# A change to a kernel

A Trainium2 kernel in raw Bass. Each change is traced through the code before it is run; then its result is given, and at the end why.

## The inputs

From the reference program:

~~~python
kernel_name = 'mk_perceiver_d1_seqx_r4_88d1f6'
~~~

The reference program's inputs, by name, type and shape:

~~~text
x: float32 [64, 64, 256]
ctx_1024: float32 [64, 256, 256]
L0_xattn_Wq: float32 [256, 1024]
L0_xattn_Wkv: float32 [256, 2048]
L0_xattn_Wo: float32 [1024, 256]
L0_xattn_bo: float32 [256]
L0_attn_Wq: float32 [256, 256]
L0_attn_Wk: float32 [256, 256]
L0_attn_Wv: float32 [256, 256]
L0_attn_ln_gamma: float32 [256]
L0_attn_ln_beta: float32 [256]
L0_ffn_w1: float32 [1024, 256]
L0_ffn_conv_w: float32 [1024, 1, 3]
L0_ffn_conv_b: float32 [1024]
L0_ffn_w2: float32 [256, 1024]
~~~

## The kernel

This version passes the check below. Parts that the changes do not touch are left out, as marked.

~~~python
from contextlib import ExitStack
import concourse.bass as bass
from concourse import mybir
ALU = mybir.AluOpType
ACT = mybir.ActivationFunctionType
AX = mybir.AxisListType
F32 = mybir.dt.float32
F16 = mybir.dt.float16
BF16 = mybir.dt.bfloat16
P = 128
B, S, NK, D = 64, 64, 256, 256
KD = D // P
HX, EX = 16, 64
INNER = HX * EX
H2, E2 = 16, 16
HID = 1024
NM = HID // P
GB = 4
NG = B // GB
GT = GB * S
QH = HX // 4
STEPS = 16
EPS = 1e-5
MAGIC = 12582912.0
NBANK = 8
BANKED = ("S", "T", "PV", "qp", "q", "lnT", "out", "y", "A2", "Aq", "Ak", "Av", "AS", "AT", "APV",
          "F2", "F3", "F4", "F5", "F6", "WS")
PAIRED = ("T", "PV", "qp", "q", "lnT", "out", "A2", "Aq", "Ak", "Av", "AT", "F2")
EXTRA = [
# ... lines 30 to 40 left out
    ([("AS", 1, 0)], [("AS", 1, 1), ("F4b", 1)], [("F5", 0), ("qp", 4, 0), ("F4c", 1)]),
    ([("qp", 4, 1)], [("APV", 0)], [("AX", 1), ("F5", 1)]),
    ([("q", 5)], [("AT", 1, 0)], [("AT", 1, 1), ("qp", 4, 2), ("CX", 0), ("LX", 2)]),
    ([("qp", 4, 3)], [("out", 2)], [("CX", 1), ("APV", 1), ("F6",), ("A7",)]),
    ([("qp", 5, 0)], [("A7a",)], [("CX", 2), ("A7b",), ("LX", 3)]),
]
WEIGHTS = {0: [("LW", 0)], 1: [("W", 0), ("LW", 1)], 4: [("W", 1), ("LW", 2)], 8: [("W", 2), ("LW", 3)],
           10: [("W", 3), ("WS", 3), ("LW", 4)], 13: [("W", 4), ("WS", 4)]}
PROLOGUE = [("X1",), ("X1a",), ("lnT",), ("WQ",), ("q", 0), ("WK",), ("q", 1), ("C0", 0), ("qp", 0, 0), ("qp", 0, 1),
            ("qp", 0, 2), ("qp", 0, 3), ("C0", 1), ("S", 0), ("EX", 0), ("qp", 1, 0), ("RC", 0), ("C0", 2), ("C0", 3)]
def present(e, i):
    cross, nxt, prev, ffn = i < NG, i < NG - 1, 1 <= i <= NG, i >= 2
    k = e[0]
    if k in ("S", "EX", "RC"):
        return cross and (e[1] < STEPS or nxt)
    if k == "T":
        return cross
    if k == "PV":
        return cross if e[1] else prev
    if k in ("qp", "q"):
        return cross and (e[1] < 4 or nxt)
    if k in ("lnT", "X0", "X1", "X1a", "LX"):
        return nxt
    if k == "CX":
        return nxt if e[1] < 3 else cross and prev
    if k == "out":
        return prev if e[1] == 3 else cross
    if k in ("y", "RB", "XB") or k[0] == "A":
        return prev
    return ffn
def events(i):
    out = []
    for s in range(STEPS):
        first, second, third = EXTRA[s]
        step = [("S", s + 1)] + first + [("T", s), ("EX", s + 1)] + second + [("RC", s + 1), ("PV", s)] + third
        out += [e for e in step if present(e, i)]
        if i == 0:
            out += WEIGHTS.get(s, [])
    return out
LISTS = {i: events(i) for i in (0, 1, 2, NG - 1, NG, NG + 1)}
FIRST_LOOP, END_LOOP = 2, NG - 1
FULL = [e for e in LISTS[2] if e[0] in BANKED]
_sevens = (-len(FULL)) % NBANK
BANK_OF = {}
# ... lines 85 to 89 left out
PRO_BANK = {}
for _n, _e in enumerate([e for e in PROLOGUE if e[0] in BANKED]):
    PRO_BANK[_e] = _n % NBANK
def freed_by_act(e):
    return e[0] in ("S", "F4", "F5")
def n_full(e):
    return int(e[0] in BANKED)
def n_pair(e):
    return int(e[0] in PAIRED)
def n_moved_d(e):
    return int(e[0] in BANKED and not freed_by_act(e))
def n_moved_a(e):
    return {"EX": 1, "F4b": 2, "F5": 1}.get(e[0], 0)
class Iteration:
    def __init__(self, key, i):
        self.key, self.i = key, i
        self.events = PROLOGUE if key < 0 else LISTS[key]
    def before(self, f, k=0):
# ... lines 108 to 126 left out
    def thru(self, f, e):
        n = self.events.index(e)
        return self.before(f, sum(f(x) for x in self.events[:n + 1]))
    def bank(self, e):
        return PRO_BANK[e] if self.key < 0 else BANK_OF[e]
    def before_key(self):
        order = [-1, 0, 1, 2, NG - 1, NG, NG + 1]
        return 2 if self.key in (2,) else order[order.index(self.key) - 1]
    def before_lists(self):
        return [LISTS[1], LISTS[2]] if self.key == 2 else [PROLOGUE if self.before_key() < 0 else LISTS[self.before_key()]]
    def thru_last(self, f, e):
        return self.before(f, -min(sum(f(y) for y in l[l.index(e) + 1:]) for l in self.before_lists()))
def release_event(e):
    return {"S": ("EX",) + e[1:], "F4": ("F4b",) + e[1:2]}.get(e[0], e)
def bank_free(it, e):
    def last_user(l, banks):
        return next((x for x in reversed(l) if x[0] in BANKED and banks[x] == it.bank(e)), None)
# ... lines 144 to 159 left out
    (f, after), = found.items()
    return f, it.before(f, -min(after))
def program(nc, x, ctx_n, ctx_t, wq, wkT, wv, wo, bo, w2q, w2k, w2v, gamma, beta, w1T, w2T, cw, cb, dist, out):
    with ExitStack() as st:
        def sb(name, shape, dt):
            return st.enter_context(nc.sbuf_tensor(name, shape, dt))
        def sem(name):
            return st.enter_context(nc.semaphore(name))
        wq_hi, wq_lo = sb("wq_hi", [P, KD, INNER], F16), sb("wq_lo", [P, KD, INNER], F16)
        wk_hi, wk_lo = sb("wk_hi", [P, HX, D], F16), sb("wk_lo", [P, HX, D], F16)
        wv_hi, wv_lo = sb("wv_hi", [P, KD, INNER], F16), sb("wv_lo", [P, KD, INNER], F16)
        wo_hi, wo_lo = sb("wo_hi", [P, 8, D], F16), sb("wo_lo", [P, 8, D], F16)
        w3_hi, w3_lo = sb("w3_hi", [P, 3, KD, D], F16), sb("w3_lo", [P, 3, KD, D], F16)
# ... lines 173 to 176 left out
        ident, identb = sb("ident", [P, P], F32), sb("identb", [P, P], BF16)
        magic = sb("magic", [P, 1], F32)
# ... lines 179 to 188 left out
        E = sb("E", [P, 2, 2, NK], F32)
        nmax, den, rden = sb("nmax", [P, 2, 2], F32), sb("den", [P, 2, 2], F32), sb("rden", [P, 2, 2], F32)
        pT_hi, pT_lo = sb("pT_hi", [P, 2, 2, QH * S], F16), sb("pT_lo", [P, 2, 2, QH * S], F16)
        o_hi, o_lo = sb("o_hi", [P, 2, KD * QH, GT], F16), sb("o_lo", [P, 2, KD * QH, GT], F16)
        oT_hi, oT_lo = sb("oT_hi", [P, 8, GT], F16), sb("oT_lo", [P, 8, GT], F16)
        x1 = sb("x1", [P, 2, D], F32)
        aT_hi, aT_lo = sb("aT_hi", [P, KD, GT], F16), sb("aT_lo", [P, KD, GT], F16)
        q2_hi, q2_lo = sb("q2_hi", [P, KD, GT], F16), sb("q2_lo", [P, KD, GT], F16)
        k2_hi, k2_lo = sb("k2_hi", [P, KD, GT], F16), sb("k2_lo", [P, KD, GT], F16)
        kd_hi, kd_lo = sb("kd_hi", [P, 8, KD, GT], F16), sb("kd_lo", [P, 8, KD, GT], F16)
        vd_hi, vd_lo = sb("vd_hi", [P, GB, 8, 2, E2 + 1], F16), sb("vd_lo", [P, GB, 8, 2, E2 + 1], F16)
        W = sb("W", [P, H2, S], F32)
        nm2, rd2 = sb("nm2", [P, 2, H2], F32), sb("rd2", [P, 2, H2], F32)
        p2_hi, p2_lo = sb("p2_hi", [P, 8, P], F16), sb("p2_lo", [P, 8, P], F16)
        x2, yo = sb("x2", [P, 2, D], F32), sb("yo", [P, 2, D], F32)
        xqT_hi, xqT_lo = sb("xqT_hi", [P, KD, GT], F16), sb("xqT_lo", [P, KD, GT], F16)
# ... lines 205 to 212 left out
        for c in "XAOF":
            z = sb(f"stat{c}", [P, 22], F32)
            stat[c] = dict(bn=z[:, 0:12].rearrange("p (t s) -> p t s", t=2), tmp=z[:, 12:18].rearrange("p (s t) -> p s t", t=2),
                           rstd=z[:, 18:20], nmr=z[:, 20:22])
        ones = nf[:, 0:P]
        stg = sT[:].rearrange("p a b -> p (a b)")
        wk_st = [o_hi[:].rearrange("p a b c -> p (a b c)").bitcast(F32), o_lo[:].rearrange("p a b c -> p (a b c)").bitcast(F32)]
        ps = [st.enter_context(nc.psum_tensor(f"bank{i}", [P, 512], F32)) for i in range(NBANK)]
        full = sem("bank_full")
        hi_ready = sem("hi_ready")
        moved_d = sem("bank_moved_by_vector")
        moved_a = sem("bank_moved_by_scalar")
        moved = {n_moved_d: moved_d, n_moved_a: moved_a}
        consts, small_in, wq_in, wk_in, wk_split, stage_in, w_hi, w_split, w_steps, w_done = (sem(n) for n in (
            "consts", "small_in", "wq_in", "wk_in", "wk_split", "stage_in", "w_hi", "w_split", "w_steps", "w_done"))
        c_in = [sem("ctx_in0"), sem("ctx_in1")]
        chi, clo = sem("ctx_hi"), sem("ctx_lo")
        x_in, xn_done, xres_in, xres_b = sem("x_in"), sem("xn_done"), sem("xres_in"), sem("xres_biased")
        max_done, exp_done, rden_done, scaled = sem("max_done"), sem("exp_done"), sem("rden_done"), sem("scaled")
        st_ready = {c: sem(f"stats_ready{c}") for c in "XAOF"}
        rs_ready = {c: sem(f"norm_ready{c}") for c in "XAOF"}
        steps_of = {c: sem(f"steps{c}") for c in "XAOF"}
        an_done, x1_beta = sem("an_done"), sem("x1_beta")
        kd_in = sem("kd_in")
        a_max, a_sub, a_exp, a_rd = sem("a_max"), sem("a_sub"), sem("a_exp"), sem("a_rd")
        on_n, on_g, x2_done = sem("on_normed"), sem("on_gamma"), sem("x2_done")
        xh_done, f_steps, xq_done = sem("xh_done"), sem("f_steps"), sem("xq_done")
        conv_mid, tap, tanh_done, s_done = sem("conv_mid"), sem("conv_tap"), sem("tanh_done"), sem("s_done")
        g_steps, sc_done, c2_done, nf_done, n_done = sem("g_steps"), sem("sc_done"), sem("c2_done"), sem("nf_done"), sem("n_done")
# ... lines 242 to 244 left out
        two = lambda t: t.rearrange("p (k t) -> p k t", k=2)
        def iterations(eng, body):
            body(Iteration(0, 0))
            body(Iteration(1, 1))
            with eng.Fori(FIRST_LOOP, END_LOOP) as i:
                body(Iteration(2, i))
            for k in (NG - 1, NG, NG + 1):
                body(Iteration(k, k))
        @block.sync
        def _(sp):
            sp.dma_start(xin[:], rows2(x[0:GT, :])).then_inc(x_in, 16)
            sp.dma_start(stg[:], wq.rearrange("(k p) e -> p k e", p=P)).then_inc(wq_in, 16)
            for r in range(2):
                for half in range(2):
                    sp.dma_start(wk_st[r][64 * half:64 * half + 64, :],
                                 wkT[r * 512:(r + 1) * 512, :].rearrange("(h e) d -> e h d", e=EX)).then_inc(wk_in, 16)
            def load_ctx(n, buf):
                sp.dma_start(cst[:, buf, 0], ctx_n[n].rearrange("(k p) d -> p k d", p=P)).then_inc(c_in[buf], 16)
                sp.dma_start(cst[:, buf, 1], ctx_t[n].rearrange("(k p) d -> p k d", p=P)).then_inc(c_in[buf], 16)
            load_ctx(0, 0)
            load_ctx(1, 1)
            sp.dma_start(x1[:], rows2(x[0:GT, :])).then_inc(xres_in, 16)
            for n in (2, 3):
                sp.wait_ge(clo, n - 1)
                load_ctx(n, n % 2)
            for dst, src in ((bo_b, bo), (gam, gamma), (bet, beta)):
                sp.dma_start(dst[:], src.rearrange("(a d) -> a d", a=1).broadcast_to([P, D])).then_inc(small_in, 16)
            for dst, src in ((dw, dist), (cws, cw), (cbs, cb)):
                sp.dma_start(dst[:], src).then_inc(small_in, 16)
            def next_ctx(i, b):
                sp.wait_ge(clo, 4 * i + (3 + b))
                load_ctx(4 * i + (4 + b), b % 2)
            def body(it):
                i = it.i
                for e in it.events:
                    k = e[0]
                    if k == "X0":
                        sp.wait_ge(xn_done, i + 1)
                        sp.dma_start(xin[:], rows2(x[bass.ds((i + 1) * GT, GT), :])).then_inc(x_in, 16)
                    elif k == "LX":
                        next_ctx(i, e[1])
                    elif k == "LW":
                        w = (wv, wo, (w2q, w2k, w2v), w1T, w2T)[e[1]]
                        sp.wait_ge(w_split, e[1] + 1)
                        if e[1] == 2:
                            for m in range(3):
                                sp.dma_start(stg[:, m * 512:(m + 1) * 512], w[m].rearrange("(k p) e -> p k e", p=P)).then_inc(stage_in, 16)
                        else:
                            sp.dma_start(stg[:], w.rearrange("(k p) e -> p k e", p=P)).then_inc(stage_in, 16)
                    elif k == "Ak":
                        sp.wait_ge(moved_d, it.thru(n_moved_d, e))
                        for h in range(8):
                            r = slice(E2 * h, E2 * h + E2)
                            sp.dma_start(kd_hi[r, h], k2_hi[r]).then_inc(kd_in, 16)
                            sp.dma_start(kd_lo[r, h], k2_lo[r]).then_inc(kd_in, 16)
                    elif k == "F6":
                        sp.wait_ge(moved_d, it.thru(n_moved_d, e))
                        sp.dma_start(rows2(out[bass.ds((i - 2) * GT, GT), :]), yo[:]).then_inc(out_in, 16)
                    elif k == "A7b" and it.key < NG:
                        sp.wait_ge(x2_done, i)
                        if it.key == 2:
                            sp.wait_ge(out_in, 16 * i - 16)
                        sp.dma_start(x1[:], rows2(x[bass.ds(i * GT, GT), :])).then_inc(xres_in, 16)
            iterations(sp, body)
            sp.wait_ge(out_in, 16 * NG)
        @block.gpsimd
        def _(pool):
            stat_const = ((neg1, -1.0), (deps, D * EPS), (fourd, 4.0 / D), (neghalf, -0.5))
            for t, v in ((ident, 0.0), (identb, 0.0), (ones, 1.0), (magic, MAGIC), (vd_hi, 0.0), (vd_lo, 0.0), (kd_hi, 0.0), (kd_lo, 0.0)) + stat_const:
                pool.memset(t[:], v).then_inc(consts, 1)
            pool.wait_ge(consts, 12)
            for m in (ident, identb):
                pool.affine_select(out=m[:], in_=m[:], compare_op=ALU.not_equal, fill=1.0, base=0,
                                   pattern=[[-1, P]], channel_multiplier=1).then_inc(consts, 1)
            for pr in range(2):
                pool.wait_ge(consts, 14 + pr)
                pool.memset(vd_hi[64 * pr:64 * pr + 64, :, :, pr, E2:E2 + 1], 1.0).then_inc(consts, 1)
            pool.wait_ge(consts, 16)
            def inverse_root(c, n):
                z, step, b = stat[c], steps_of[c], 9 * n
                bn, tmp = z["bn"], z["tmp"]
                tt = lambda o, a, b, op: pool.tensor_tensor(o, a, b, op)
                pool.wait_ge(st_ready[c], n + 1)
                tt(tmp[:, 0, :], bn[:, :, 1], bn[:, :, 4], ALU.add).then_inc(step, 1)
                tt(tmp[:, 1, :], bn[:, :, 1], bn[:, :, 4], ALU.subtract).then_inc(step, 1)
                tt(tmp[:, 2, :], bn[:, :, 2], deps[:], ALU.add).then_inc(step, 1)
                pool.wait_ge(step, b + 3)
                tt(tmp[:, 2, :], tmp[:, 2, :], bn[:, :, 5], ALU.add).then_inc(step, 1)
                tt(tmp[:, 1, :], tmp[:, 1, :], tmp[:, 1, :], ALU.mult).then_inc(step, 1)
                tt(tmp[:, 0, :], tmp[:, 0, :], neg1[:], ALU.mult).then_inc(step, 1)
                pool.wait_ge(step, b + 6)
                tt(tmp[:, 2, :], tmp[:, 2, :], fourd[:], ALU.mult).then_inc(step, 1)
                pool.wait_ge(step, b + 7)
                tt(tmp[:, 2, :], tmp[:, 2, :], tmp[:, 1, :], ALU.add).then_inc(step, 1)
                pool.wait_ge(step, b + 8)
                tt(tmp[:, 2, :], tmp[:, 2, :], neghalf[:], ALU.pow).then_inc(step, 1)
                pool.wait_ge(step, b + 9)
                tt(z["rstd"][:], tmp[:, 2, :], tmp[:, 2, :], ALU.add)
                tt(z["nmr"][:], tmp[:, 0, :], tmp[:, 2, :], ALU.mult).then_inc(rs_ready[c], 1)
            def split_low(n, b):
                pool.wait_ge(chi, n + 1)
                pool.tensor_tensor(c_lo[:, b], cst[:, b % 2], c_hi[:, b], ALU.subtract).then_inc(clo, 1)
            def scale(idx, slot):
                pool.wait_ge(rden_done, idx + 1)
                pool.tensor_tensor(E[:, slot], E[:, slot], rden[:, slot, :].unsqueeze(2).broadcast_to([P, 2, NK]),
                                   ALU.mult).then_inc(scaled, 1)
            def body(it):
                i = it.i
                for e in it.events:
                    k = e[0]
                    if k == "C0":
                        split_low(e[1], e[1])
                    elif k == "RC":
                        scale(16 * i + e[1], e[1] % 2)
                    elif k == "CX":
                        split_low(4 * i + (4 + e[1] if e[1] < 3 else 3), e[1])
                    elif k == "X1":
                        inverse_root("X", i + 1 if it.key >= 0 else 0)
                    elif k == "A1":
                        inverse_root("A", i - 1)
                    elif k == "A7":
                        inverse_root("O", i - 1)
                    elif k == "F1":
                        inverse_root("F", i - 2)
                    elif k == "RB":
                        pool.wait_ge(xres_in, 16 * i)
                        pool.tensor_tensor(x1[:], x1[:], bo_b[:].unsqueeze(1).broadcast_to([P, 2, D]), ALU.add).then_inc(xres_b, 1)
                    elif k == "XB":
                        pool.wait_ge(an_done, i)
                        pool.tensor_tensor(x1[:], x1[:], bet[:].unsqueeze(1).broadcast_to([P, 2, D]), ALU.add).then_inc(x1_beta, 1)
                    elif k == "AS" and e[2] == 1:
                        pool.wait_ge(a_max, 2 * i + (e[1] - 1))
                        pool.tensor_tensor(W[:], W[:], nm2[:, e[1]].unsqueeze(2).broadcast_to([P, H2, S]), ALU.add).then_inc(a_sub, 1)
                    elif k == "A7b":
                        pool.wait_ge(on_n, i)
                        pool.tensor_tensor(on[:], on[:], gam[:].unsqueeze(1).broadcast_to([P, 2, D]), ALU.mult).then_inc(on_g, 1)
                        pool.wait_ge(on_g, i)
                        pool.tensor_tensor(x2[:], on[:], x1[:], ALU.add).then_inc(x2_done, 1)
            body(Iteration(-1, 0))
            pool.wait_ge(small_in, 96)
            iterations(pool, body)
        @block.scalar
        def _(act):
            def normalise(c, n, dst, src, done):
                act.wait_ge(rs_ready[c], n + 1)
                z = stat[c]
                for t in range(2):
                    last = act.activation(dst[:, t, :], src[:, t, :], ACT.Identity, scale=z["rstd"][:, t:t + 1], bias=z["nmr"][:, t:t + 1])
                last.then_inc(done, 1)
            def split_high(b, cnt):
                act.wait_ge(c_in[b % 2], cnt)
                act.activation(c_hi[:, b], cst[:, b % 2], ACT.Copy).then_inc(chi, 1)
            def body(it):
                i = it.i
                for e in it.events:
                    k = e[0]
                    if k in BANKED:
                        bank = ps[it.bank(e)]
                    if k in PAIRED:
                        act.wait_ge(full, it.thru(n_full, e))
                    if k == "WQ":
                        act.wait_ge(wq_in, 16)
                        act.activation(wq_hi[:].rearrange("p a b -> p (a b)"), stg[:], ACT.Copy).then_inc(w_hi, 1)
                    elif k == "WK":
                        act.wait_ge(wk_in, 64)
                        for r in range(2):
                            act.activation(wk_hi[:, 8 * r:8 * r + 8, :].rearrange("p a b -> p (a b)"), wk_st[r], ACT.Copy).then_inc(w_hi, 1)
                    elif k == "C0":
                        split_high(e[1], 32 * (e[1] // 2 + 1))
                    elif k == "lnT":
                        act.activation(xT_hi[:], two(bank[:]), ACT.Copy).then_inc(hi_ready, 1)
                    elif k == "q":
                        par = e[1] % 2
                        for pr in range(2):
                            r = slice(64 * pr, 64 * pr + 64)
                            last = act.activation(qs[r, par, pr::2, :], two(bank[r, :]), ACT.Copy, scale=EX ** -0.5)
                        last.then_inc(hi_ready, 1)
                    elif k == "qp":
                        act.activation(qp_hi[:, e[1] % 2, :, :, e[2], :], bank[:].rearrange("p (k b q) -> p k b q", k=KD, b=GB),
# ... lines 424 to 426 left out
                    elif k == "PV":
                        quarter, b = divmod((e[1] - 1) % STEPS, GB)
                        act.activation(o_hi[:, quarter % 2, :, b * S:(b + 1) * S], bank[:].rearrange("p (h q) -> p h q", q=S),
                                       ACT.Copy).then_inc(hi_ready, 1)
                    elif k == "out":
                        act.activation(oT_hi[:, 2 * e[1]:2 * e[1] + 2, :], two(bank[:]), ACT.Copy).then_inc(hi_ready, 1)
                    elif k == "A2":
                        act.activation(aT_hi[:], two(bank[:]), ACT.Copy).then_inc(hi_ready, 1)
                    elif k == "Aq":
                        act.activation(q2_hi[:], two(bank[:]), ACT.Copy).then_inc(hi_ready, 1)
                    elif k == "Ak":
                        act.activation(k2_hi[:], two(bank[:]), ACT.Copy).then_inc(hi_ready, 1)
                    elif k == "Av":
                        for pr in range(2):
                            r = slice(64 * pr, 64 * pr + 64)
                            last = act.activation(vd_hi[r, :, :, pr, 0:E2], bank[r, :].rearrange("p (b h e) -> p b h e", b=GB, h=8), ACT.Copy)
                        last.then_inc(hi_ready, 1)
                    elif k == "AT":
                        act.activation(p2_hi[:, 4 * e[2]:4 * e[2] + 4, :], bank[:].rearrange("p (h t) -> p h t", h=4), ACT.Copy).then_inc(hi_ready, 1)
                    elif k == "F2":
                        act.activation(xqT_hi[:], two(bank[:]), ACT.Copy).then_inc(hi_ready, 1)
                    elif k == "EX":
                        idx, slot = 16 * i + e[1], e[1] % 2
# ... lines 450 to 507 left out
        def _(dve):
            def statistics(c, src):
                for t in range(2):
                    last = dve.bn_stats(stat[c]["bn"][:, t, :], src[:, t, :])
                last.then_inc(st_ready[c], 1)
            def split_weight(dst, src, hi, n):
                dve.wait_ge(w_hi, n)
                return dve.tensor_tensor(dst, src, hi, ALU.subtract)
            def body(it):
                i = it.i
                for e in it.events:
                    k = e[0]
                    if k in BANKED:
                        bank = ps[it.bank(e)]
                    def low(dst, src, hi):
                        dve.wait_ge(hi_ready, it.thru(n_pair, e))
                        return dve.tensor_tensor(dst, src, hi, ALU.subtract)
                    if k == "WQ":
                        split_weight(wq_lo[:].rearrange("p a b -> p (a b)"), stg[:], wq_hi[:].rearrange("p a b -> p (a b)"), 1).then_inc(w_split, 1)
                    elif k == "WK":
                        for r in range(2):
                            last = split_weight(wk_lo[:, 8 * r:8 * r + 8, :].rearrange("p a b -> p (a b)"), wk_st[r],
                                                wk_hi[:, 8 * r:8 * r + 8, :].rearrange("p a b -> p (a b)"), 2 + r)
                        last.then_inc(wk_split, 1)
                    elif k == "S":
                        slot = e[1] % 2
                        dve.wait_ge(full, it.thru(n_full, e))
                        dve.tensor_reduce(nmax[:, slot, :], two(bank[:]), AX.X, ALU.max, negate=True).then_inc(max_done, 1)
                    elif k == "RC":
                        slot = e[1] % 2
                        dve.wait_ge(moved_a, it.thru(n_moved_a, ("EX", e[1])))
                        dve.reciprocal(rden[:, slot, :], den[:, slot, :]).then_inc(rden_done, 1)
                    elif k == "T":
                        low(pT_lo[:, e[1] % 2], two(bank[:]), pT_hi[:, e[1] % 2]).then_inc(moved_d, 1)
                    elif k == "PV":
                        quarter, b = divmod((e[1] - 1) % STEPS, GB)
# ... lines 544 to 571 left out
                    elif k == "A7":
                        dve.wait_ge(moved_d, it.thru(n_moved_d, ("APV", 1)))
                        statistics("O", on)
                    elif k == "F1":
                        dve.wait_ge(x2_done, i - 1)
                        statistics("F", x2)
                    elif k == "A2":
                        low(aT_lo[:], two(bank[:]), aT_hi[:]).then_inc(moved_d, 1)
                    elif k == "Aq":
                        low(q2_lo[:], two(bank[:]), q2_hi[:]).then_inc(moved_d, 1)
                    elif k == "Ak":
                        low(k2_lo[:], two(bank[:]), k2_hi[:]).then_inc(moved_d, 1)
                    elif k == "Av":
                        for pr in range(2):
                            r = slice(64 * pr, 64 * pr + 64)
                            last = low(vd_lo[r, :, :, pr, 0:E2], bank[r, :].rearrange("p (b h e) -> p b h e", b=GB, h=8), vd_hi[r, :, :, pr, 0:E2])
                        last.then_inc(moved_d, 1)
                    elif k == "AS":
                        t, m = e[1:]
                        dve.wait_ge(full, it.thru(n_full, e))
                        dve.tensor_tensor(W[:, 8 * m:8 * m + 8, :], bank[:].rearrange("p (h k) -> p h k", h=8),
                                          dw[:].unsqueeze(1).broadcast_to([P, 8, S]), ALU.mult).then_inc(moved_d, 1)
                        if m == 1:
                            dve.wait_ge(moved_d, it.thru(n_moved_d, e))
# ... lines 596 to 664 left out
                    elif k == "F6":
# ... lines 666 to 669 left out
                        for t in range(2):
                            last = dve.scalar_tensor_tensor(yo[:, t, :], bank[:, t * D:(t + 1) * D], c2[:, t:t + 1], x2[:, t, :], ALU.mult, ALU.add)
                        last.then_inc(moved_d, 1)
                    elif k == "W":
                        j = e[1]
                        if j < 2:
                            lo, hi = ((wv_lo, wv_hi), (wo_lo, wo_hi))[j]
                            split_weight(lo[:].rearrange("p a b -> p (a b)"), stg[:], hi[:].rearrange("p a b -> p (a b)"), 4 + j).then_inc(w_split, 1)
                        elif j == 2:
                            split_weight(w3_lo[:], stg[:, 0:1536].rearrange("p (w k e) -> p w k e", w=3, k=KD), w3_hi[:], 6).then_inc(w_split, 1)
                        else:
                            dve.wait_ge(stage_in, 96 + 16 * (j - 3))
                            dve.tensor_reduce(wsum[:, j - 3:j - 2], stg[:], AX.X, ALU.add, apply_absolute_value=True).then_inc(w_steps, 1)
                    elif k == "WS":
                        j = e[1] - 3
                        b = 6 * j
                        tt = (t1, t2)[j]
                        dve.wait_ge(full, it.thru(n_full, e))
                        dve.tensor_scalar(wsc[:, j:j + 1], bank[:, 0:1], 1.0 / (HID * D), 1e-5, ALU.mult, ALU.max).then_inc(moved_d, 1)
                        dve.wait_ge(moved_d, it.thru(n_moved_d, e))
                        dve.reciprocal(winv[:, j:j + 1], wsc[:, j:j + 1]).then_inc(w_steps, 1)
                        dve.wait_ge(w_steps, b + 2)
                        dve.tensor_scalar(stg[:], stg[:], winv[:, j:j + 1], MAGIC, ALU.mult, ALU.add).then_inc(w_steps, 1)
                        dve.wait_ge(w_steps, b + 3)
                        dve.tensor_scalar(stg[:], stg[:], MAGIC, 1.0, ALU.subtract, ALU.min).then_inc(w_steps, 1)
                        dve.wait_ge(w_steps, b + 4)
                        dve.tensor_scalar(tt[:].rearrange("p a b -> p (a b)"), stg[:], -1.0, None, ALU.max).then_inc(w_steps, 1)
                        if j == 0:
                            dve.wait_ge(small_in, 96)
                            dve.tensor_scalar(cws[:], cws[:], wsc[:, 0:1], None, ALU.mult).then_inc(w_steps, 1)
                            dve.wait_ge(w_steps, b + 6)
                            dve.memset(wsum[:, 1:2], 0.0).then_inc(w_split, 1)
                        else:
                            dve.wait_ge(w_steps, b + 5)
                            dve.memset(wsum[:, 0:1], 0.0).then_inc(w_done, 1)
            body(Iteration(-1, 0))
            iterations(dve, body)
        @block.tensor
        def _(pe):
            def mm3(o, pairs):
                n, k = 3 * len(pairs), 0
                for ah, al, bh, bl in pairs:
                    for a, b in ((ah, bh), (ah, bl), (al, bh)):
                        last = pe.matmul(o, a, b, start=(k == 0), stop=(k == n - 1))
                        k += 1
                return last
            def body(it):
                i = it.i
                def whole(e):
                    pe.wait_ge(moved_d, it.thru(n_moved_d, e))
                for e in it.events:
# ... lines 721 to 727 left out
                    if k == "lnT":
                        pe.wait_ge(xn_done, i + 2 if it.key >= 0 else 1)
                        for kk in range(KD):
                            for t in range(2):
                                last = pe.transpose(bank[:, kk * GT + t * P:kk * GT + (t + 1) * P], xn[:, t, kk * P:(kk + 1) * P], ident[:])
                    elif k == "q":
                        w = e[1]
                        if it.key < 0:
                            pe.wait_ge(w_split, 1)
                            whole(("lnT",))
                        elif w == 4:
                            whole(("lnT",))
                        for m in range(2):
                            c = ((w % 4) * 2 + m) * P
                            last = mm3(bank[:, m * GT:(m + 1) * GT],
                                       [(wq_hi[:, kk, c:c + P], wq_lo[:, kk, c:c + P], xT_hi[:, kk, :], xT_lo[:, kk, :]) for kk in range(KD)])
                    elif k == "qp":
                        w, h = e[1:]
                        if it.key < 0 and e == ("qp", 0, 0):
                            pe.wait_ge(wk_split, 1)
                        if ("q", w) in it.events:
                            whole(("q", w))
                        for m in range(KD):
                            for j, wk in enumerate((wk_hi, wk_lo)):
                                last = pe.matmul(bank[:, m * GT:(m + 1) * GT], wk[:, (w % 4) * QH + h, m * P:(m + 1) * P],
                                                 qs[:, w % 2, h, :], start=(j == 0), stop=(j == 1))
# ... lines 754 to 773 left out
                    elif k == "PV":
# ... lines 775 to 778 left out
                        else:
                            pe.wait_ge(moved_d, it.thru_last(n_moved_d, ("T", s)))
                        for kk in range(KD):
                            last = mm3(bank[:, kk * 256:(kk + 1) * 256],
                                       [(c_hi[:, b, 0, kt, kk * P:(kk + 1) * P], c_lo[:, b, 0, kt, kk * P:(kk + 1) * P],
                                         pT_hi[:, s % 2, kt, :], pT_lo[:, s % 2, kt, :]) for kt in range(2)])
                    elif k == "out":
                        c = e[1]
                        if it.key == 0 and c == 0:
                            pe.wait_ge(w_split, 2)
                        whole(("PV", (4 * c + 4) % STEPS))
                        for pp in range(2):
                            n = 0
                            for kk in range(KD):
                                for wa, oa in ((wv_hi, o_hi), (wv_hi, o_lo), (wv_lo, o_hi)):
                                    for pr in range(2):
# ... lines 795 to 798 left out
                                    n += 1
                    elif k == "y":
                        t = e[1]
                        if t == 0:
                            whole(("out", 3))
                        if it.key == 1 and t == 0:
                            pe.wait_ge(w_split, 5)
                            pe.wait_ge(w_done, 1)
                        last = mm3(bank[:, 0:D],
                                   [(oT_hi[:, kk, t * P:(t + 1) * P], oT_lo[:, kk, t * P:(t + 1) * P], wo_hi[:, kk, :], wo_lo[:, kk, :])
                                    for kk in range(8)])
                    elif k in ("A2", "F2"):
                        src = an if k == "A2" else xh
                        pe.wait_ge(an_done if k == "A2" else xq_done, i if k == "A2" else i - 1)
                        for kk in range(KD):
                            for t in range(2):
# ... lines 815 to 830 left out
                                                         wa[:, 2, kk, pr * P:(pr + 1) * P], start=(j == 0), stop=(j == 5))
                                    j += 1
                    elif k == "AS":
                        t, m = e[1:]
                        if m == 0:
                            whole(("Aq",))
                            pe.wait_ge(kd_in, 256 * i)
                        for j, (qa, ka) in enumerate(((q2_hi, kd_hi), (q2_hi, kd_lo), (q2_lo, kd_hi))):
                            for b2 in range(2):
                                b = 2 * t + b2
                                last = pe.matmul(bank[64 * b2:64 * b2 + 64, :], qa[:, m, b * S:(b + 1) * S],
                                                 ka[:, :, m, b * S:(b + 1) * S], start=(j == 0), stop=(j == 2))
                    elif k == "AT":
# ... lines 844 to 884 left out
                                last = pe.matmul(bank[:, t * D:(t + 1) * D], nT[:, t, j, :], t2[:, j, :], start=(j == 0), stop=(j == NM - 1))
                    elif k == "WS":
                        j = e[1] - 3
                        pe.wait_ge(w_steps, 6 * j + 1)
                        last = pe.matmul(bank[:, 0:1], ones[:], wsum[:, j:j + 1], start=True, stop=True)
                    last.then_inc(full, 1)
            pe.wait_ge(consts, 16)
            body(Iteration(-1, 0))
            iterations(pe, body)
def kernel(x, ctx_1024, L0_xattn_Wq, L0_xattn_Wkv, L0_xattn_Wo, L0_xattn_bo, L0_attn_Wq, L0_attn_Wk, L0_attn_Wv,
           L0_attn_ln_gamma, L0_attn_ln_beta, L0_ffn_w1, L0_ffn_conv_w, L0_ffn_conv_b, L0_ffn_w2):
    import numpy as _np
    import concourse.bacc as _bacc
    from concourse import mybir as _mybir
    from concourse.bass_utils import run_bass_kernel_spmd as _run
    nc = _bacc.Bacc("TRN2", target_bir_lowering=False, num_devices=1)
    a = lambda v: _np.ascontiguousarray(_np.asarray(v))
    c, kv = a(ctx_1024), a(L0_xattn_Wkv)
    pos = _np.arange(S)
    dist = (_np.abs(pos[None, :] - pos[:, None]) / float(S) * D ** -0.5).astype(_np.float32)
    arrays = {
        "x": a(x).reshape(B * S, D), "ctx_n": c, "ctx_t": a(c.transpose(0, 2, 1)),
        "wq": a(L0_xattn_Wq), "wkT": a(kv[:, :INNER].T), "wv": a(kv[:, INNER:]), "wo": a(L0_xattn_Wo), "bo": a(L0_xattn_bo),
        "w2q": a(a(L0_attn_Wq).T), "w2k": a(a(L0_attn_Wk).T),
        "w2v": a(a(L0_attn_Wv).reshape(H2 // 2, 2, E2, D).transpose(3, 1, 0, 2).reshape(D, D)),
        "gamma": a(L0_attn_ln_gamma), "beta": a(L0_attn_ln_beta),
        "w1T": a(a(L0_ffn_w1).T), "w2T": a(a(L0_ffn_w2).T),
        "cw": a(a(L0_ffn_conv_w)[:, 0].reshape(NM, P, 3).transpose(1, 0, 2)), "cb": a(a(L0_ffn_conv_b).reshape(NM, P).T),
        "dist": _np.concatenate([dist, dist]),
    }
    aps = [nc.dram_tensor("in_" + n, v.shape, _mybir.dt.float32, kind="ExternalInput").ap() for n, v in arrays.items()]
    o = nc.dram_tensor("out_dram", (B * S, D), _mybir.dt.float32, kind="ExternalOutput").ap()
    program(nc, *aps, o)
    r = _run(nc, [{"in_" + n: v for n, v in arrays.items()}], core_ids=[0])
    return r.results[0]["out_dram"].reshape(B, S, D)
~~~

## The check

Each version is built for the chip and then run in the instruction-level simulator with its race detector on. The run must end, and the outputs must be finite and agree with the reference within bounds. A version can fail by a data race, a semaphore race, a deadlock, NaN or inf, wrong values, a read of memory that it has not written, or a refusal by the build. The simulator fills memory that was never written with NaN and refuses most reads of bytes that still belong to an earlier tile.

## Change 1, to the kernel above

~~~diff
--- before.py
+++ after.py
@@ -44,10 +44,10 @@
     ([("qp", 4, 3)], [("out", 2)], [("CX", 1), ("APV", 1), ("F6",), ("A7",)]),
     ([("qp", 5, 0)], [("A7a",)], [("CX", 2), ("A7b",), ("LX", 3)]),
 ]
-WEIGHTS = {0: [("LW", 0)], 1: [("W", 0), ("LW", 1)], 4: [("W", 1), ("LW", 2)], 8: [("W", 2), ("LW", 3)],
+WEIGHTS = {0: [("WQ", 2), ("C0", 2), ("WQ", 3), ("WK", 2), ("WK", 3), ("C0", 3), ("LW", 0)], 1: [("W", 0), ("LW", 1)], 4: [("W", 1), ("LW", 2)], 8: [("W", 2), ("LW", 3)],
            10: [("W", 3), ("WS", 3), ("LW", 4)], 13: [("W", 4), ("WS", 4)]}
-PROLOGUE = [("X1",), ("X1a",), ("lnT",), ("WQ",), ("q", 0), ("WK",), ("q", 1), ("C0", 0), ("qp", 0, 0), ("qp", 0, 1),
-            ("qp", 0, 2), ("qp", 0, 3), ("C0", 1), ("S", 0), ("EX", 0), ("qp", 1, 0), ("RC", 0), ("C0", 2), ("C0", 3)]
+PROLOGUE = [("X1",), ("X1a",), ("WQ", 0), ("lnT",), ("q", 0), ("WK", 0), ("C0", 0), ("WQ", 1), ("qp", 0, 0), ("qp", 0, 1),
+            ("q", 1), ("qp", 0, 2), ("qp", 0, 3), ("WK", 1), ("S", 0), ("EX", 0), ("qp", 1, 0), ("C0", 1), ("RC", 0)]
 def present(e, i):
     cross, nxt, prev, ffn = i < NG, i < NG - 1, 1 <= i <= NG, i >= 2
     k = e[0]
@@ -194,8 +194,10 @@
         x1 = sb("x1", [P, 2, D], F32)
         aT_hi, aT_lo = sb("aT_hi", [P, KD, GT], F16), sb("aT_lo", [P, KD, GT], F16)
         q2_hi, q2_lo = sb("q2_hi", [P, KD, GT], F16), sb("q2_lo", [P, KD, GT], F16)
-        k2_hi, k2_lo = sb("k2_hi", [P, KD, GT], F16), sb("k2_lo", [P, KD, GT], F16)
-        kd_hi, kd_lo = sb("kd_hi", [P, 8, KD, GT], F16), sb("kd_lo", [P, 8, KD, GT], F16)
+        k2 = sb("k2", [P, 2, KD, GT], F16)
+        k2_hi, k2_lo = k2[:, 0], k2[:, 1]
+        kd = sb("kd", [P, 8, 2, KD, GT], F16)
+        kd_hi, kd_lo = kd[:, :, 0], kd[:, :, 1]
         vd_hi, vd_lo = sb("vd_hi", [P, GB, 8, 2, E2 + 1], F16), sb("vd_lo", [P, GB, 8, 2, E2 + 1], F16)
         W = sb("W", [P, H2, S], F32)
         nm2, rd2 = sb("nm2", [P, 2, H2], F32), sb("rd2", [P, 2, H2], F32)
@@ -216,15 +218,18 @@
                            rstd=z[:, 18:20], nmr=z[:, 20:22])
         ones = nf[:, 0:P]
         stg = sT[:].rearrange("p a b -> p (a b)")
-        wk_st = [o_hi[:].rearrange("p a b c -> p (a b c)").bitcast(F32), o_lo[:].rearrange("p a b c -> p (a b c)").bitcast(F32)]
+        wq_st = stg.rearrange("p (k e) -> p k e", k=KD)
+        wk_st = [o[:, r].rearrange("p a b -> p (a b)").bitcast(F32) for o in (o_hi, o_lo) for r in range(2)]
         ps = [st.enter_context(nc.psum_tensor(f"bank{i}", [P, 512], F32)) for i in range(NBANK)]
         full = sem("bank_full")
         hi_ready = sem("hi_ready")
         moved_d = sem("bank_moved_by_vector")
         moved_a = sem("bank_moved_by_scalar")
         moved = {n_moved_d: moved_d, n_moved_a: moved_a}
-        consts, small_in, wq_in, wk_in, wk_split, stage_in, w_hi, w_split, w_steps, w_done = (sem(n) for n in (
-            "consts", "small_in", "wq_in", "wk_in", "wk_split", "stage_in", "w_hi", "w_split", "w_steps", "w_done"))
+        wq_in, wk_in, wq_high, wk_high, wq_split, wk_split = (sem(n) for n in (
+            "wq_in", "wk_in", "wq_high", "wk_high", "wq_split", "wk_split"))
+        consts, small_in, stage_in, w_hi, w_split, w_steps, w_done = (sem(n) for n in (
+            "consts", "small_in", "stage_in", "w_hi", "w_split", "w_steps", "w_done"))
         c_in = [sem("ctx_in0"), sem("ctx_in1")]
         chi, clo = sem("ctx_hi"), sem("ctx_lo")
         x_in, xn_done, xres_in, xres_b = sem("x_in"), sem("xn_done"), sem("xres_in"), sem("xres_biased")
@@ -232,7 +237,7 @@
         st_ready = {c: sem(f"stats_ready{c}") for c in "XAOF"}
         rs_ready = {c: sem(f"norm_ready{c}") for c in "XAOF"}
         steps_of = {c: sem(f"steps{c}") for c in "XAOF"}
-        an_done, x1_beta = sem("an_done"), sem("x1_beta")
+        padded, an_done, x1_beta = sem("padded"), sem("an_done"), sem("x1_beta")
         kd_in = sem("kd_in")
         a_max, a_sub, a_exp, a_rd = sem("a_max"), sem("a_sub"), sem("a_exp"), sem("a_rd")
         on_n, on_g, x2_done = sem("on_normed"), sem("on_gamma"), sem("x2_done")
@@ -253,16 +258,21 @@
         @block.sync
         def _(sp):
             sp.dma_start(xin[:], rows2(x[0:GT, :])).then_inc(x_in, 16)
-            sp.dma_start(stg[:], wq.rearrange("(k p) e -> p k e", p=P)).then_inc(wq_in, 16)
-            for r in range(2):
+            def load_quarter(w):
+                c = w * QH * EX
+                sp.dma_start(wq_st[:, :, c:c + 256], wq[:, c:c + 256].rearrange("(k p) e -> p k e", p=P)).then_inc(wq_in, 16)
                 for half in range(2):
-                    sp.dma_start(wk_st[r][64 * half:64 * half + 64, :],
-                                 wkT[r * 512:(r + 1) * 512, :].rearrange("(h e) d -> e h d", e=EX)).then_inc(wk_in, 16)
+                    sp.dma_start(wk_st[w][64 * half:64 * half + 64, :],
+                                 wkT[c:c + 256, :].rearrange("(h e) d -> e h d", e=EX)).then_inc(wk_in, 16)
             def load_ctx(n, buf):
                 sp.dma_start(cst[:, buf, 0], ctx_n[n].rearrange("(k p) d -> p k d", p=P)).then_inc(c_in[buf], 16)
                 sp.dma_start(cst[:, buf, 1], ctx_t[n].rearrange("(k p) d -> p k d", p=P)).then_inc(c_in[buf], 16)
+            load_quarter(0)
             load_ctx(0, 0)
+            load_quarter(1)
             load_ctx(1, 1)
+            load_quarter(2)
+            load_quarter(3)
             sp.dma_start(x1[:], rows2(x[0:GT, :])).then_inc(xres_in, 16)
             for n in (2, 3):
                 sp.wait_ge(clo, n - 1)
@@ -285,7 +295,7 @@
                         next_ctx(i, e[1])
                     elif k == "LW":
                         w = (wv, wo, (w2q, w2k, w2v), w1T, w2T)[e[1]]
-                        sp.wait_ge(w_split, e[1] + 1)
+                        sp.wait_ge(w_split if e[1] else wq_split, e[1] or 4)
                         if e[1] == 2:
                             for m in range(3):
                                 sp.dma_start(stg[:, m * 512:(m + 1) * 512], w[m].rearrange("(k p) e -> p k e", p=P)).then_inc(stage_in, 16)
@@ -295,8 +305,7 @@
                         sp.wait_ge(moved_d, it.thru(n_moved_d, e))
                         for h in range(8):
                             r = slice(E2 * h, E2 * h + E2)
-                            sp.dma_start(kd_hi[r, h], k2_hi[r]).then_inc(kd_in, 16)
-                            sp.dma_start(kd_lo[r, h], k2_lo[r]).then_inc(kd_in, 16)
+                            sp.dma_start(kd[r, h], k2[r]).then_inc(kd_in, 16)
                     elif k == "F6":
                         sp.wait_ge(moved_d, it.thru(n_moved_d, e))
                         sp.dma_start(rows2(out[bass.ds((i - 2) * GT, GT), :]), yo[:]).then_inc(out_in, 16)
@@ -310,16 +319,13 @@
         @block.gpsimd
         def _(pool):
             stat_const = ((neg1, -1.0), (deps, D * EPS), (fourd, 4.0 / D), (neghalf, -0.5))
-            for t, v in ((ident, 0.0), (identb, 0.0), (ones, 1.0), (magic, MAGIC), (vd_hi, 0.0), (vd_lo, 0.0), (kd_hi, 0.0), (kd_lo, 0.0)) + stat_const:
+            for t, v in ((ident, 0.0), (identb, 0.0), (ones, 1.0), (magic, MAGIC)) + stat_const:
                 pool.memset(t[:], v).then_inc(consts, 1)
-            pool.wait_ge(consts, 12)
+            pool.wait_ge(consts, 8)
             for m in (ident, identb):
                 pool.affine_select(out=m[:], in_=m[:], compare_op=ALU.not_equal, fill=1.0, base=0,
                                    pattern=[[-1, P]], channel_multiplier=1).then_inc(consts, 1)
-            for pr in range(2):
-                pool.wait_ge(consts, 14 + pr)
-                pool.memset(vd_hi[64 * pr:64 * pr + 64, :, :, pr, E2:E2 + 1], 1.0).then_inc(consts, 1)
-            pool.wait_ge(consts, 16)
+            pool.wait_ge(consts, 10)
             def inverse_root(c, n):
                 z, step, b = stat[c], steps_of[c], 9 * n
                 bn, tmp = z["bn"], z["tmp"]
@@ -381,6 +387,12 @@
                         pool.wait_ge(on_g, i)
                         pool.tensor_tensor(x2[:], on[:], x1[:], ALU.add).then_inc(x2_done, 1)
             body(Iteration(-1, 0))
+            for t in (vd_hi, vd_lo, kd):
+                pool.memset(t[:], 0.0).then_inc(padded, 1)
+            for pr in range(2):
+                pool.wait_ge(padded, 3 + pr)
+                pool.memset(vd_hi[64 * pr:64 * pr + 64, :, :, pr, E2:E2 + 1], 1.0).then_inc(padded, 1)
+            pool.wait_ge(padded, 5)
             pool.wait_ge(small_in, 96)
             iterations(pool, body)
         @block.scalar
@@ -403,12 +415,13 @@
                     if k in PAIRED:
                         act.wait_ge(full, it.thru(n_full, e))
                     if k == "WQ":
-                        act.wait_ge(wq_in, 16)
-                        act.activation(wq_hi[:].rearrange("p a b -> p (a b)"), stg[:], ACT.Copy).then_inc(w_hi, 1)
+                        w = e[1]
+                        act.wait_ge(wq_in, 16 * w + 16)
+                        act.activation(wq_hi[:, :, 256 * w:256 * w + 256], wq_st[:, :, 256 * w:256 * w + 256], ACT.Copy).then_inc(wq_high, 1)
                     elif k == "WK":
-                        act.wait_ge(wk_in, 64)
-                        for r in range(2):
-                            act.activation(wk_hi[:, 8 * r:8 * r + 8, :].rearrange("p a b -> p (a b)"), wk_st[r], ACT.Copy).then_inc(w_hi, 1)
+                        w = e[1]
+                        act.wait_ge(wk_in, 32 * w + 32)
+                        act.activation(wk_hi[:, QH * w:QH * w + QH, :].rearrange("p a b -> p (a b)"), wk_st[w], ACT.Copy).then_inc(wk_high, 1)
                     elif k == "C0":
                         split_high(e[1], 32 * (e[1] // 2 + 1))
                     elif k == "lnT":
@@ -435,7 +448,7 @@
                     elif k == "Aq":
                         act.activation(q2_hi[:], two(bank[:]), ACT.Copy).then_inc(hi_ready, 1)
                     elif k == "Ak":
-                        act.activation(k2_hi[:], two(bank[:]), ACT.Copy).then_inc(hi_ready, 1)
+                        act.activation(k2_hi, two(bank[:]), ACT.Copy).then_inc(hi_ready, 1)
                     elif k == "Av":
                         for pr in range(2):
                             r = slice(64 * pr, 64 * pr + 64)
@@ -523,12 +536,14 @@
                         dve.wait_ge(hi_ready, it.thru(n_pair, e))
                         return dve.tensor_tensor(dst, src, hi, ALU.subtract)
                     if k == "WQ":
-                        split_weight(wq_lo[:].rearrange("p a b -> p (a b)"), stg[:], wq_hi[:].rearrange("p a b -> p (a b)"), 1).then_inc(w_split, 1)
+                        c = slice(256 * e[1], 256 * e[1] + 256)
+                        dve.wait_ge(wq_high, e[1] + 1)
+                        dve.tensor_tensor(wq_lo[:, :, c], wq_st[:, :, c], wq_hi[:, :, c], ALU.subtract).then_inc(wq_split, 1)
                     elif k == "WK":
-                        for r in range(2):
-                            last = split_weight(wk_lo[:, 8 * r:8 * r + 8, :].rearrange("p a b -> p (a b)"), wk_st[r],
-                                                wk_hi[:, 8 * r:8 * r + 8, :].rearrange("p a b -> p (a b)"), 2 + r)
-                        last.then_inc(wk_split, 1)
+                        h = slice(QH * e[1], QH * e[1] + QH)
+                        dve.wait_ge(wk_high, e[1] + 1)
+                        dve.tensor_tensor(wk_lo[:, h, :].rearrange("p a b -> p (a b)"), wk_st[e[1]],
+                                          wk_hi[:, h, :].rearrange("p a b -> p (a b)"), ALU.subtract).then_inc(wk_split, 1)
                     elif k == "S":
                         slot = e[1] % 2
                         dve.wait_ge(full, it.thru(n_full, e))
@@ -580,7 +595,7 @@
                     elif k == "Aq":
                         low(q2_lo[:], two(bank[:]), q2_hi[:]).then_inc(moved_d, 1)
                     elif k == "Ak":
-                        low(k2_lo[:], two(bank[:]), k2_hi[:]).then_inc(moved_d, 1)
+                        low(k2_lo, two(bank[:]), k2_hi).then_inc(moved_d, 1)
                     elif k == "Av":
                         for pr in range(2):
                             r = slice(64 * pr, 64 * pr + 64)
@@ -674,9 +689,9 @@
                         j = e[1]
                         if j < 2:
                             lo, hi = ((wv_lo, wv_hi), (wo_lo, wo_hi))[j]
-                            split_weight(lo[:].rearrange("p a b -> p (a b)"), stg[:], hi[:].rearrange("p a b -> p (a b)"), 4 + j).then_inc(w_split, 1)
+                            split_weight(lo[:].rearrange("p a b -> p (a b)"), stg[:], hi[:].rearrange("p a b -> p (a b)"), 1 + j).then_inc(w_split, 1)
                         elif j == 2:
-                            split_weight(w3_lo[:], stg[:, 0:1536].rearrange("p (w k e) -> p w k e", w=3, k=KD), w3_hi[:], 6).then_inc(w_split, 1)
+                            split_weight(w3_lo[:], stg[:, 0:1536].rearrange("p (w k e) -> p w k e", w=3, k=KD), w3_hi[:], 3).then_inc(w_split, 1)
                         else:
                             dve.wait_ge(stage_in, 96 + 16 * (j - 3))
                             dve.tensor_reduce(wsum[:, j - 3:j - 2], stg[:], AX.X, ALU.add, apply_absolute_value=True).then_inc(w_steps, 1)
@@ -732,8 +747,9 @@
                                 last = pe.transpose(bank[:, kk * GT + t * P:kk * GT + (t + 1) * P], xn[:, t, kk * P:(kk + 1) * P], ident[:])
                     elif k == "q":
                         w = e[1]
+                        if it.key <= 0:
+                            pe.wait_ge(wq_split, w + 1 if w < 4 else 4)
                         if it.key < 0:
-                            pe.wait_ge(w_split, 1)
                             whole(("lnT",))
                         elif w == 4:
                             whole(("lnT",))
@@ -743,8 +759,8 @@
                                        [(wq_hi[:, kk, c:c + P], wq_lo[:, kk, c:c + P], xT_hi[:, kk, :], xT_lo[:, kk, :]) for kk in range(KD)])
                     elif k == "qp":
                         w, h = e[1:]
-                        if it.key < 0 and e == ("qp", 0, 0):
-                            pe.wait_ge(wk_split, 1)
+                        if it.key <= 0 and w < 4:
+                            pe.wait_ge(wk_split, w + 1)
                         if ("q", w) in it.events:
                             whole(("q", w))
                         for m in range(KD):
@@ -785,7 +801,7 @@
                     elif k == "out":
                         c = e[1]
                         if it.key == 0 and c == 0:
-                            pe.wait_ge(w_split, 2)
+                            pe.wait_ge(w_split, 1)
                         whole(("PV", (4 * c + 4) % STEPS))
                         for pp in range(2):
                             n = 0
@@ -802,7 +818,7 @@
                         if t == 0:
                             whole(("out", 3))
                         if it.key == 1 and t == 0:
-                            pe.wait_ge(w_split, 5)
+                            pe.wait_ge(w_split, 4)
                             pe.wait_ge(w_done, 1)
                         last = mm3(bank[:, 0:D],
                                    [(oT_hi[:, kk, t * P:(t + 1) * P], oT_lo[:, kk, t * P:(t + 1) * P], wo_hi[:, kk, :], wo_lo[:, kk, :])
@@ -834,7 +850,7 @@
                         t, m = e[1:]
                         if m == 0:
                             whole(("Aq",))
-                            pe.wait_ge(kd_in, 256 * i)
+                            pe.wait_ge(kd_in, 128 * i)
                         for j, (qa, ka) in enumerate(((q2_hi, kd_hi), (q2_hi, kd_lo), (q2_lo, kd_hi))):
                             for b2 in range(2):
                                 b = 2 * t + b2
@@ -888,7 +904,7 @@
                         pe.wait_ge(w_steps, 6 * j + 1)
                         last = pe.matmul(bank[:, 0:1], ones[:], wsum[:, j:j + 1], start=True, stop=True)
                     last.then_inc(full, 1)
-            pe.wait_ge(consts, 16)
+            pe.wait_ge(consts, 10)
             body(Iteration(-1, 0))
             iterations(pe, body)
 def kernel(x, ctx_1024, L0_xattn_Wq, L0_xattn_Wkv, L0_xattn_Wo, L0_xattn_bo, L0_attn_Wq, L0_attn_Wk, L0_attn_Wv,
~~~

### Trace

1. The diff in order.
   - WEIGHTS[0] gains WQ 2, C0 2, WQ 3, WK 2, WK 3, C0 3. PROLOGUE is reordered and keeps WQ 0/1, WK 0/1, C0 0/1.
   - k2 and kd each become one tensor holding hi and lo. `wq_st` views `stg`, and `wk_st` becomes four half-buffers of o_hi/o_lo.
   - Semaphores wq_high, wk_high, wq_split and padded are new.
   - SP gains `load_quarter`, LW 0 gets a new wait, and the kd copies halve from 16 to 8.
   - Pool's `consts` ends at 10, and the vd/kd memsets move after the prologue body.
   - ACT and DVE split the weights by quarter; the w_hi thresholds drop by 3.
   - PE waits on wq_split and wk_split per quarter. w_split waits drop by 1, kd_in becomes 128*i, and consts becomes 10.

2. Shapes and aliases.
   - o_hi is [P, 2, 8, 256] F16, so `o[:, r]` has 2048 F16, or 1024 F32. A quarter of wkT has QH*D = 4*256 = 1024 values per partition, so it fits.
   - wk_st[0..3] are o_hi[:,0], o_hi[:,1], o_lo[:,0], o_lo[:,1].
   - `wq_st[:, :, c:c+256]` with c = 0, 256, 512, 768 tiles [P, 2, 1024] without overlap.
   - `kd[r, h]` and `k2[r]` are both [16, 2, 2, 256], and the old names stay as views. No operand is illegal.

3. Is an o half overwritten while a weight quarter still lies in it? PV 0 needs `prev`, so in iteration 0 the first PV is PV 1 at step 1, quarter 0.
   - ACT writes o_hi[:,0] after waiting on `full` for PV 1. PE reached that matmul after qp(0,·), which waited wk_split >= 1, so DVE had read wk_st[0].
   - o_hi[:,1] is first written at PV 5. PE had passed qp(1,0), with wk_split >= 2.
   - o_lo is written by DVE, whose WK 2 and WK 3 stand in step 0; before PV 1, DVE's RC 2 waits for ACT's EX 2, which waits for DVE's S 2, issued after both. WK 2 and WK 3 waited wk_high >= 3 and >= 4, so ACT's reads are done as well.
   All four halves are ordered.

4. Can the moved splits deadlock?
   - Prologue: ACT runs WQ 0, lnT, q 0, WK 0, C0 0, WQ 1, qp, q 1, then later WK 1 and qp(1,0). PE's q 1 needs wq_split 2, whose WQ 1 precedes it on ACT and DVE. qp(1,0) needs wk_split 2, and WK 1 precedes it.
   - SP waits clo >= 1 and >= 2 before loading contexts 2 and 3. Pool supplies both from C0 0 and C0 1 in the prologue, so small_in can reach 96 before Pool's iterations.
   - C0 2 and C0 3 then come in step 0 on ACT and Pool, with c_in[0] and c_in[1] at 64.
   - The EXTRA rows that place q 2 and q 3 are left out. The printed q 5 at step 13 fits later placement, but does not prove it.
   No cycle shows in the printed lines.

5. The renumbered counts. WQ and WK formerly gave w_hi three increments, so W 0, 1, 2 now wait 1, 2, 3 instead of 4, 5, 6. w_split loses the WQ increment: W 0 gives 1, W 1 gives 2, W 2 gives 3, WS 3 gives 4. LW 1..4 wait 1..4, `out` waits 1 and `y` waits 4. LW 0 waits wq_split 4, after DVE's last read of stg. kd_in is 8 copies * 16 = 128 per iteration. These agree.

6. Do the late memsets come before their users? consts reaches 8 memsets + 2 affine_selects = 10. The padded values reach 3, then 4, then 5, and Pool waits 5 before its iterations. vd and kd are first written by others in iteration 1 (Av, Ak). Those follow A2, which waits an_done, which follows Pool's A1 through rs_ready["A"]. The ordering holds.

7. How do the quarter loads signal? SP issues, with no wait between, `load_quarter(0)`, `load_ctx(0, 0)`, `load_quarter(1)`, `load_ctx(1, 1)`, `load_quarter(2)`, `load_quarter(3)`. Each quarter issues one DMA with `.then_inc(wq_in, 16)` and two with `.then_inc(wk_in, 16)`. So four DMAs are in flight on wq_in (total 64) and eight on wk_in (total 128).
   - ACT waits `act.wait_ge(wq_in, 16 * w + 16)`: 16, 32, 48, 64. It waits `act.wait_ge(wk_in, 32 * w + 32)`: 32, 64, 96, 128.

8. Does something make 16 mean quarter 0? Each participating DMA engine posts its own increment, and the Trainium skill's page on DMA states that completion is not FIFO per issuing engine. It also states that with two DMAs in flight on one semaphore, a wait for the earlier one's multiple of 16 can pass on the later one's early completions.
   - Example: 12 increments of quarter 0 plus 4 of quarter 1 make wq_in 16 while part of quarter 0 has not landed.
   - For wk_in >= 32, the third copy, which is quarter 1's first half, can fill in for the second.
   - No SP wait separates load_quarter(0) from load_quarter(1), since the waits on clo come after all four. Nothing ties quarter 1's issue to ACT's first wait.
   Only the last waits, 64 and 128, name every increment. Six of the eight thresholds can be met by different increments.

9. Is this new? The old lines waited wq_in 16 on a single DMA, and wk_in 64 on all four. The other printed streams either wait for the total (small_in 96, the two copies of c_in at 32, kd_in) or hold back the next DMA (clo before a context buffer is reused, w_split before stg, xn_done before xin). The quarters drop that discipline.
   - Consequence: `act.activation(wq_hi[:, :, 256 * w:256 * w + 256], ...)` may read stg while its DMA still writes, so a data race would ride on the same wait. The ambiguous wait itself is met first.

10. Weighing. Buffers, counts, padding and the printed event order hold. The one fault is the partial waits on wq_in and wk_in with several DMAs in flight, present from the first ACT weight event. A detector of waits that different increments can meet should report it. The remaining doubt is whether it treats one queue's DMAs as ordered, in which case the version would run through. The forecast is a semaphore race.

Verdict before the run: it fails with a semaphore race (chance of passing: 17 in 100).

### Result

The version failed with a semaphore race.

~~~text
SemaphoreRace: Activation (I-867) waits for semaphore $104 wq_in >= 16, which can be met by SP (I-53) (incremented it to 16) and also by SP (I-63) (incremented it to 48): on hardware the wait may pass after either.
~~~

## Trying a fix

Step 8 of the trace found this fault. Activation (I-867) is the `wq_in` wait of `WQ` 0, for 16; SP (I-53) and SP (I-63) are likely the loads of quarters 0 and 2. Each quarter needs its own pair of semaphores, `wk_in` included.

~~~diff
--- before.py
+++ after.py
@@ -227,6 +227,6 @@
         moved_a = sem("bank_moved_by_scalar")
         moved = {n_moved_d: moved_d, n_moved_a: moved_a}
-        wq_in, wk_in, wq_high, wk_high, wq_split, wk_split = (sem(n) for n in (
-            "wq_in", "wk_in", "wq_high", "wk_high", "wq_split", "wk_split"))
+        wq_in, wk_in = [sem(f"wq_in{w}") for w in range(4)], [sem(f"wk_in{w}") for w in range(4)]
+        wq_high, wk_high, wq_split, wk_split = (sem(n) for n in ("wq_high", "wk_high", "wq_split", "wk_split"))
         consts, small_in, stage_in, w_hi, w_split, w_steps, w_done = (sem(n) for n in (
             "consts", "small_in", "stage_in", "w_hi", "w_split", "w_steps", "w_done"))
@@ -261,8 +261,8 @@
             def load_quarter(w):
                 c = w * QH * EX
-                sp.dma_start(wq_st[:, :, c:c + 256], wq[:, c:c + 256].rearrange("(k p) e -> p k e", p=P)).then_inc(wq_in, 16)
+                sp.dma_start(wq_st[:, :, c:c + 256], wq[:, c:c + 256].rearrange("(k p) e -> p k e", p=P)).then_inc(wq_in[w], 16)
                 for half in range(2):
                     sp.dma_start(wk_st[w][64 * half:64 * half + 64, :],
-                                 wkT[c:c + 256, :].rearrange("(h e) d -> e h d", e=EX)).then_inc(wk_in, 16)
+                                 wkT[c:c + 256, :].rearrange("(h e) d -> e h d", e=EX)).then_inc(wk_in[w], 16)
             def load_ctx(n, buf):
                 sp.dma_start(cst[:, buf, 0], ctx_n[n].rearrange("(k p) d -> p k d", p=P)).then_inc(c_in[buf], 16)
@@ -417,9 +417,9 @@
                     if k == "WQ":
                         w = e[1]
-                        act.wait_ge(wq_in, 16 * w + 16)
+                        act.wait_ge(wq_in[w], 16)
                         act.activation(wq_hi[:, :, 256 * w:256 * w + 256], wq_st[:, :, 256 * w:256 * w + 256], ACT.Copy).then_inc(wq_high, 1)
                     elif k == "WK":
                         w = e[1]
-                        act.wait_ge(wk_in, 32 * w + 32)
+                        act.wait_ge(wk_in[w], 32)
                         act.activation(wk_hi[:, QH * w:QH * w + QH, :].rearrange("p a b -> p (a b)"), wk_st[w], ACT.Copy).then_inc(wk_high, 1)
                     elif k == "C0":
~~~

Every wait now names the whole total of its quarter's semaphore, 16 from one copy or 32 from two, so no other load can meet it. Six more semaphores should fit. The main risk is a second fault behind the first: the left-out `EXTRA` rows could place `q` 2 ahead of `WQ` 2, or an alias of `stg` or `o_lo` could race. The printed spacing makes both unlikely. Chance of passing: 85 in 100.

The patched version passed the check.

The run confirms that whole-total waits per quarter remove the race and that no second fault stood behind it in this check; the patched version was not run on a chip. The patch cures the fault, keeps all loads in flight and adds no order, at the price of six more semaphores. SP waits between the quarter loads would also do, but would give up their overlap. The forecast's risk about `q` 2 rested on the left-out `EXTRA` rows.

## Why change 1 failed

The message and the Trainium skill's DMA page show that DMAs in flight on one semaphore can fill each other's counts. A wait that counts DMAs' increments is safe only from increments that are ordered after it or after the increments that it counts, and the loads of the later quarters were ordered after neither. The original had one `wq_in` DMA and a `wk_in` wait for all 64.

A chip could be harmed: that page reports stale data measured on trn2 for this pattern. ACT could split a quarter not fully landed (not run).

The trace in hindsight. The forecast of a semaphore race was right, and steps 7 and 8 decided it.

Step 10's doubt whether the detector treats one queue's DMAs as ordered is settled for this wait: it does not order these loads' increments of `wq_in`. Step 4 rested on left-out `EXTRA` rows for q 2 and q 3, and said so; the patched version's pass shows no deadlock there. The data race in step 9 is a consequence of the same wait, and the patched version's per-quarter semaphores remove it.

To carry over. When several DMAs share a semaphore, check that every increment that a wait does not count is ordered after the wait or after the increments that it counts. Without such an order a wait for the first part's share is ambiguous, even on one issuing queue; a wait for the whole total leaves no increment uncounted.
